# A change to a kernel

A Trainium2 kernel in raw Bass. Each change is traced through the code before it is run; then its result is given, and at the end why.

## The inputs

The reference program's inputs, by name, type and shape:

~~~text
x: float32 [4, 1024, 256]
ctx_1024: float32 [4, 64, 256]
mask_BxSxS2_ik1: int32 [4, 1024, 64]
L0_xattn_w_q: float32 [256, 256]
L0_xattn_b_q: float32 [256]
L0_xattn_w_k: float32 [256, 256]
L0_xattn_b_k: float32 [256]
L0_xattn_w_v: float32 [256, 256]
L0_xattn_b_v: float32 [256]
L0_xattn_w_o: float32 [256, 256]
L0_xattn_b_o: float32 [256]
L0_xattn_ln_gamma: float32 [256]
L0_xattn_ln_beta: float32 [256]
~~~

## The kernel

This version passes the check below. Parts that the changes do not touch are left out, as marked.

~~~python
from contextlib import ExitStack
import numpy as np
import concourse.bass as bass
from concourse import mybir
F32 = mybir.dt.float32
F32R = mybir.dt.float32r
I32 = mybir.dt.int32
ALU = mybir.AluOpType
ACT = mybir.ActivationFunctionType
AX_X = mybir.AxisListType.X
P = 128
BATCHES, QUERIES, KEYS, D = 4, 1024, 64, 256
HEADS = 16
DK = D // HEADS
CHUNK = 512
TILES = CHUNK // P
PER_BATCH = QUERIES // CHUNK
CHUNKS = BATCHES * PER_BATCH
PAIRS = HEADS // 2
QUADS = 4
PC = D // P
SCALE = float(DK) ** -0.5
BIG = 2.0 ** 100
EPS = 1e-5
NQ, NM = 3, 4
BLOCKS = CHUNK // 32
IDENT, PAIR_BLOCK, HALF_BLOCK = 0, P, P + 2
SELECT = HALF_BLOCK + 4
ONES = SELECT + 4
KEY_ROWS = ONES + 32
CONSTS = KEY_ROWS + 2 * KEYS
def build(nc, xT, x, maskT, ctxT, wq, wk, wv, wo, bias_cols, bias_rows, consts, out):
    with ExitStack() as ctx:
        def sb(name, shape, dt=F32):
            return ctx.enter_context(nc.sbuf_tensor(name, shape, dt))
        def bank(name, n=1):
            return ctx.enter_context(nc.psum_tensor(name, [P, n, 512], F32))
        def sem(name):
            return ctx.enter_context(nc.semaphore(name))
        con = sb("con", [P, CONSTS])
        bcol = sb("bcol", [P, 4])
        brow = sb("brow", [P, 4, D])
        ctx_t = sb("ctx_t", [P, PC, BATCHES + 1, KEYS])
        wq_sb = sb("wq_sb", [P, PC, D])
        wk_sb = sb("wk_sb", [P, PC, D])
        wv_sb = sb("wv_sb", [P, PC, D])
        wo_sb = sb("wo_sb", [P, PC, D])
# ... lines 48 to 54 left out
        v_bd = sb("v_bd", [P, BATCHES, PAIRS, 32])
# ... lines 56 to 58 left out
        m_sb = sb("m_sb", [P, 2, 2, CHUNK], I32)
        mask = sb("mask", [P, NM, 2, CHUNK], F32R)
        q_sb = sb("q_sb", [P, NQ, 2, CHUNK])
        q_mask = sb("q_mask", [P, 2, 2, 2, CHUNK], F32R)
        nmax = sb("nmax", [P, 2, TILES, P])
        neg = sb("neg", [P, 2, CHUNK], F32R)
        probs = sb("probs", [P, 2, QUADS, CHUNK])
        den_t = sb("den_t", [P, BLOCKS, 32])
        rec_t = sb("rec_t", [P, BLOCKS, 2])
        rec = sb("rec", [P, CHUNK])
        cn = sb("cn", [P, 2, 2, CHUNK])
        x_sb = sb("x_sb", [P, 3, TILES, D])
        res = sb("res", [P, 2, TILES, D])
        stat = sb("stat", [P, 2, TILES, 6])
        mv = sb("mv", [P, 2, TILES, 2])
        veps = sb("veps", [P, 2, TILES])
        rstd = sb("rstd", [P, 2, TILES])
        nmean = sb("nmean", [P, 2, TILES])
        shift = sb("shift", [P, 2, TILES])
        half_neg = sb("half_neg", [P, TILES])
        y = sb("y", [P, 2, TILES, D])
        ps_s = bank("ps_s", 4)
        ps_c = bank("ps_c")
        ps_d = bank("ps_d")
        ps_w = bank("ps_w", 2)
        in_con, in_ctx, in_wk, in_wq, in_wv, in_wo, in_rows, in_bias = (sem(n) for n in (
            "in_con", "in_ctx", "in_wk", "in_wq", "in_wv", "in_wo", "in_rows", "in_bias"))
        in_xt = [sem(f"in_xt{i}") for i in range(2)]
        in_mask = [sem(f"in_mask{i}") for i in range(2)]
        in_x = [sem(f"in_x{i}") for i in range(3)]
        k_done, v_done, q_done, max_done, turn_done = (sem(n) for n in (
            "k_done", "v_done", "q_done", "max_done", "turn_done"))
        s_done, pv_done, pd_done, o_done = sem("s_done"), sem("pv_done"), sem("pd_done"), sem("o_done")
        wqh_done, const_done, kid_done, xh_done, qe_done = (sem(n) for n in (
            "wqh_done", "const_done", "kid_done", "xh_done", "qe_done"))
        e_done, neg_done, y_done = sem("e_done"), sem("neg_done"), sem("y_done")
        wql_done, kt_done, vbd_done, nm_done = (sem(n) for n in ("wql_done", "kt_done", "vbd_done", "nm_done"))
        dent_done, rect_done, rec_done, cn_done = (sem(n) for n in ("dent_done", "rect_done", "rec_done", "cn_done"))
        res_done, bn_done, mv_done = sem("res_done"), sem("bn_done"), sem("mv_done")
        last_gam_done, last_bet_done = sem("last_gam_done"), sem("last_bet_done")
        fill_done, khalf_done, kpair_done, xl_done, mask_done, xb_done = (sem(n) for n in (
            "fill_done", "khalf_done", "kpair_done", "xl_done", "mask_done", "xb_done"))
        ln_done, gam_done, bet_done = sem("ln_done"), sem("gam_done"), sem("bet_done")
        mk_in = [sem(f"mk_in{i}") for i in range(2)]
        q_in = [[sem(f"q_in{j}_{i}") for i in range(2)] for j in range(2)]
        stored = [sem(f"stored{i}") for i in range(2)]
        LAST = CHUNKS - 1
        GROUPS = 2 * CHUNKS
        HALVES = 2 * TILES
        def rows(half):
            return slice(64 * half, 64 * half + 64)
        def quad_rows(quad):
            return slice(32 * quad, 32 * quad + 32)
        def query_bank(c, j):
            return ps_s[:, j] if c == 0 else ps_s[:, 0] if (c, j) == (1, 0) else ps_w[:, 0]
        def max_bank(c, i):
            return ps_s[:, 2 + i % 2] if c == 0 else ps_w[:, 1]
        def value_bank(b):
            return (ps_c, ps_d)[b // 2]
        def out_bank(c, i):
            n = 2 * c + i - (2 * LAST - 3)
            return ps_w[:, n % 2 if n >= 0 else 0]
        def y_of(c):
            return xt_sb[:, c % 2].rearrange("p a (t d) -> p (a t) d", d=D) if c == LAST else y[:, c % 2]
        def new_batch(step):
            return step // 2 + 1 if step % 2 == 0 and step // 2 + 1 < BATCHES else None
        block = ctx.enter_context(nc.Block())
        @block.sync
        def _(sp):
            def load_xt(c):
                if c >= 2:
                    sp.wait_ge(xl_done, c - 1)
                    sp.wait_ge(xh_done, c - 1)
                sp.dma_start(xt_sb[:, c % 2], xT[c]).then_inc(in_xt[c % 2], 16)
            def load_mask(c):
                if c >= 2:
                    sp.wait_ge(mask_done, c - 1)
                for a in range(2):
                    sp.dma_start(m_sb[:, c % 2, a], maskT[c, 32 * a:32 * a + 32].unsqueeze(0)
                                 .to_broadcast([QUADS, 32, CHUNK])).then_inc(in_mask[c % 2], 16)
            def load_x(c):
                if c >= 3:
                    sp.wait_ge(res_done, 2 * (c - 2))
                sp.dma_start(x_sb[:, c % 3], x[c]).then_inc(in_x[c % 3], 16)
            def copy_mask(c):
                sp.wait_ge(mask_done, c + 1)
                if c >= 2:
                    sp.wait_ge(max_done, HALVES * (c - 1))
                for quad in range(QUADS):
                    r = quad_rows(quad)
                    sp.dma_start(q_mask[r, c % 2, 1 - quad // 2].bitcast(F32),
                                 mask[r, c % NM, quad % 2].bitcast(F32).unsqueeze(1).to_broadcast([32, 2, CHUNK])
                                 ).then_inc(mk_in[c % 2], 16)
            def copy_queries(c, j):
                sp.wait_ge(qe_done, 2 * c + j + 1)
                if c >= 2:
                    sp.wait_ge(max_done, HALVES * (c - 1))
                for half in range(2):
                    sp.dma_start(q_mask[rows(half), c % 2, half, j].bitcast(F32), q_sb[rows(half), c % NQ, j]
                                 ).then_inc(q_in[j][c % 2], 16)
            def store(c):
                sp.wait_ge(bet_done, 2 * (c + 1))
                sp.dma_start(out[c], y_of(c)).then_inc(stored[c % 2], 16)
            def store_half(c, i):
                if (c, i) == (LAST - 1, 0):
                    sp.wait_ge(bet_done, 2 * c + 1)
                elif c == LAST - 1:
                    sp.wait_ge(last_bet_done, 1)
                else:
                    sp.wait_ge(last_bet_done, 1 + 2 * (i + 1))
                two = slice(2 * i, 2 * i + 2)
                sp.dma_start(out[c, :, two], y_of(c)[:, two]).then_inc(stored[c % 2], 16)
            sp.dma_start(wq_sb[:], wq).then_inc(in_wq, 16)
            load_xt(0)
            load_mask(0)
            load_xt(1)
            sp.dma_start(wv_sb[:], wv).then_inc(in_wv, 16)
            load_mask(1)
            sp.dma_start(brow[:], bias_rows.to_broadcast([P, 4, D])).then_inc(in_rows, 16)
            copy_mask(0)
            load_mask(2)
            load_xt(2)
            copy_queries(0, 0)
            copy_mask(1)
            copy_queries(0, 1)
            load_xt(3)
            load_mask(3)
            sp.dma_start(wo_sb[:], wo).then_inc(in_wo, 16)
            load_x(0)
            copy_queries(1, 0)
            copy_queries(1, 1)
            load_x(1)
            load_x(2)
            for s in range(CHUNKS):
# ... lines 193 to 202 left out
                    copy_queries(s + 2, 0)
                    copy_queries(s + 2, 1)
            store(LAST - 2)
            for c, i in ((LAST - 1, 1), (LAST - 1, 0), (LAST, 0), (LAST, 1)):
                store_half(c, i)
            for c in (LAST - 1, LAST):
                sp.wait_ge(stored[c % 2], 16 * (c // 2 + 2))
        @block.tensor
        def _(pe):
# ... lines 212 to 247 left out
            def max_scores(c, i):
# ... lines 249 to 251 left out
                    pe.wait_ge(mk_in[c % 2], 16 * QUADS * (c // 2 + 1))
                    pe.wait_ge(khalf_done, 4 * (b + 1))
                    pe.wait_ge(kid_done, 2 if b == 0 else 4)
                if t == 0:
                    pe.wait_ge(q_in[j][c % 2], 16 * 2 * (c // 2 + 1))
                if c == 0:
                    if i >= 2:
                        pe.wait_ge(nm_done, i - 1)
# ... lines 260 to 269 left out
            def turn_max(c):
                pe.wait_ge(nm_done, HALVES * (c + 1))
                if c == 0:
                    pe.wait_ge(in_con, 16)
                    pe.wait_ge(kt_done, 2)
                for t in range(TILES):
                    mm = pe.transpose(ps_w[:, 1, t * P:(t + 1) * P], nmax[:, c % 2, t], con[:, IDENT:IDENT + P])
                mm.then_inc(turn_done, 1)
# ... lines 278 to 303 left out
            def values(c, j):
                g = 2 * c + j
                b = c // PER_BATCH
                if g == 0:
                    pe.wait_ge(vbd_done, 5)
                else:
                    pe.wait_ge(cn_done, g)
                for quad in range(QUADS):
                    pe.wait_ge(e_done, QUADS * g + quad + 1)
                    mm = pe.matmul(ps_c[quad_rows(quad), 0], v_bd[:, b, QUADS * j + quad], probs[:, g % 2, quad],
                                   start=True, stop=True)
                mm.then_inc(pv_done, 1)
                for quad in range(QUADS):
                    mm = pe.matmul(ps_d[quad_rows(quad), 0], con[:, ONES:ONES + 32], probs[:, g % 2, quad],
                                   start=True, stop=True)
                mm.then_inc(pd_done, 1)
            def output(c, i, t):
                if t == 0:
                    if (c, i) == (0, 0):
                        pe.wait_ge(in_wo, 16)
# ... lines 324 to 331 left out
                    else:
                        pe.wait_ge(res_done, n - 1)
                for j in range(PC):
                    mm = pe.matmul(out_bank(c, i)[:, t * 256:t * 256 + 256],
                                   cn[:, c % 2, j, (2 * i + t) * P:(2 * i + t + 1) * P], wo_sb[:, j],
                                   start=j == 0, stop=j == PC - 1)
                if t == 1:
                    mm.then_inc(o_done, 1)
            project_keys()
            project_queries(0, 0)
            project_queries(0, 1)
            project_values(0)
# ... lines 344 to 355 left out
            for s in range(CHUNKS):
# ... lines 357 to 374 left out
                scores(s, 1)
                if front < CHUNKS:
                    max_scores(front, 4)
                if s >= 1:
                    output(s - 1, 0, 0)
                if front < CHUNKS:
                    max_scores(front, 5)
                if s >= 1:
                    output(s - 1, 0, 1)
                if front < CHUNKS:
                    max_scores(front, 6)
                values(s, 0)
                if front < CHUNKS:
                    max_scores(front, 7)
                if ahead < CHUNKS:
                    project_queries(ahead, 1)
                if front < CHUNKS:
                    turn_max(front)
            for t in range(2):
                output(LAST - 1, 1, t)
            values(LAST, 1)
            for i in range(2):
                for t in range(2):
                    output(LAST, i, t)
        @block.scalar
        def _(act):
            def high_x(c):
                act.wait_ge(in_xt[c % 2], 16 * (c // 2 + 1))
                if c >= 2:
                    act.wait_ge(q_done, 2 * (c - 1))
                act.activation(xt_h[:, c % 2], xt_sb[:, c % 2], ACT.Copy).then_inc(xh_done, 1)
            def queries_out(c, j):
                act.wait_ge(q_done, 2 * c + j + 1)
                if c >= NQ:
                    act.wait_ge(s_done, PAIRS * (c - NQ + 1))
                    act.wait_ge(max_done, HALVES * (c - NQ + 1))
                act.activation(q_sb[:, c % NQ, j], query_bank(c, j), ACT.Identity,
                               bias=bcol[:, j:j + 1]).then_inc(qe_done, 1)
            def identity_rows(slot):
                for half in range(2):
                    other = rows(1 - half)
                    act.activation(k_half[other, slot, half].rearrange("p j h k -> p (j h) k"),
                                   con[other, IDENT + 64 * (1 - half):IDENT + 64 * (1 - half) + KEYS].unsqueeze(1)
                                   .to_broadcast([64, 8, KEYS]), ACT.Copy).then_inc(kid_done, 1)
            def exponentials(c, j):
                g = 2 * c + j
                if g >= 2:
                    act.wait_ge(pd_done, g - 1)
                for quad in range(QUADS):
                    act.wait_ge(s_done, QUADS * g + quad + 1)
                    act.activation(probs[:, g % 2, quad], ps_s[:, quad], ACT.Exp).then_inc(e_done, 1)
            def negative_max(c):
                act.wait_ge(turn_done, c + 1)
                if c >= 2:
                    act.wait_ge(s_done, PAIRS * (c - 1))
                act.activation(neg[:, c % 2], ps_w[:, 1], ACT.Copy).then_inc(neg_done, 1)
            def normalised(c, order=range(TILES)):
                act.wait_ge(ln_done, 4 * (c + 1))
                if c >= 2:
                    act.wait_ge(stored[c % 2], 16 * (c // 2))
                for t in order:
                    act.activation(y[:, c % 2, t], res[:, c % 2, t], ACT.Identity, bias=shift[:, c % 2, t:t + 1],
                                   scale=rstd[:, c % 2, t:t + 1]).then_inc(y_done, 1)
            act.dma_start(wk_sb[:], wk).then_inc(in_wk, 16)
            act.dma_start(ctx_t[:], ctxT).then_inc(in_ctx, 16)
            act.dma_start(con[:], consts).then_inc(in_con, 16)
            act.dma_start(bcol[:], bias_cols).then_inc(in_bias, 16)
            act.wait_ge(in_wq, 16)
            act.activation(wq_h[:], wq_sb[:], ACT.Copy).then_inc(wqh_done, 1)
            high_x(0)
            act.wait_ge(in_con, 16)
            identity_rows(0)
            act.wait_ge(in_bias, 16)
            queries_out(0, 0)
            high_x(1)
            queries_out(0, 1)
            act.activation(key_rows[:], con[:, KEY_ROWS:KEY_ROWS + 2 * KEYS].rearrange("p (a k) -> p a k", a=2)
                           .unsqueeze(2).to_broadcast([P, 2, 2, KEYS]), ACT.Copy).then_inc(const_done, 1)
# ... lines 453 to 459 left out
            for s in range(CHUNKS):
# ... lines 461 to 464 left out
                    queries_out(s + 2, 0)
                if s == 0:
                    identity_rows(1)
                if s == LAST:
                    normalised(s - 2)
                exponentials(s, 1)
                if 2 <= s < LAST:
                    normalised(s - 2)
                if s + 2 < CHUNKS:
                    queries_out(s + 2, 1)
                if s + 1 < CHUNKS:
                    negative_max(s + 1)
            normalised(LAST - 1, (2, 3, 0, 1))
        @block.vector
        def _(dve):
            def low_x(c):
                dve.wait_ge(xh_done, c + 1)
                dve.tensor_tensor(xt_l[:, c % 2], xt_sb[:, c % 2], xt_h[:, c % 2].bitcast(F32),
                                  ALU.subtract).then_inc(xl_done, 1)
# ... lines 484 to 513 left out
            def divide(c, j):
                g = 2 * c + j
                dve.wait_ge(pd_done, g + 1)
                dve.transpose(den_t[:].rearrange("p b r -> p (b r)"), ps_d[:, 0]).then_inc(dent_done, 1)
                dve.wait_ge(dent_done, g + 1)
                dve.reciprocal(rec_t[:], den_t[:, :, 0:2]).then_inc(rect_done, 1)
                dve.wait_ge(rect_done, g + 1)
# ... lines 521 to 525 left out
                dve.wait_ge(pv_done, g + 1)
                if c >= 2:
                    dve.wait_ge(o_done, 2 * (c - 1))
                dve.tensor_tensor(cn[:, c % 2, j], ps_c[:, 0], rec[:], ALU.mult).then_inc(cn_done, 1)
            def residual(c, i):
                dve.wait_ge(o_done, 2 * c + i + 1)
                dve.wait_ge(xb_done, c + 1)
                if c >= 2:
                    dve.wait_ge(y_done, TILES * (c - 1))
                two = slice(2 * i, 2 * i + 2)
                dve.tensor_tensor(res[:, c % 2, two], out_bank(c, i).rearrange("p (t d) -> p t d", t=2),
                                  x_sb[:, c % 3, two], ALU.add).then_inc(res_done, 1)
            def moments(c, i):
                n = 2 * c + i + 1
                dve.wait_ge(res_done, n)
                if c >= 2:
                    dve.wait_ge(ln_done, 4 * (c - 1))
                for t in (2 * i, 2 * i + 1):
                    dve.bn_stats(stat[:, c % 2, t], res[:, c % 2, t]).then_inc(bn_done, 1)
                dve.wait_ge(bn_done, 2 * n)
                for t in (2 * i, 2 * i + 1):
                    dve.bn_aggr(mv[:, c % 2, t], stat[:, c % 2, t]).then_inc(mv_done, 1)
            def affine():
                c, two = LAST - 1, slice(2, 4)
                dve.wait_ge(y_done, TILES * c + 2)
                dve.tensor_tensor(y[:, c % 2, two], y[:, c % 2, two], brow[:, 2].unsqueeze(1).to_broadcast([P, 2, D]),
                                  ALU.mult).then_inc(last_gam_done, 1)
                dve.wait_ge(last_gam_done, 1)
                dve.tensor_tensor(y[:, c % 2, two], y[:, c % 2, two], brow[:, 3].unsqueeze(1).to_broadcast([P, 2, D]),
                                  ALU.add).then_inc(last_bet_done, 1)
            def centred(i):
                c = LAST
                dve.wait_ge(mv_done, TILES * c + 2 * i + 2)
                for t in (2 * i, 2 * i + 1):
                    dve.scalar_tensor_tensor(y_of(c)[:, t], res[:, c % 2, t], mv[:, c % 2, t, 0:1], brow[:, 2],
                                             ALU.subtract, ALU.mult).then_inc(last_gam_done, 1)
            def scaled(i):
                c = LAST
                dve.wait_ge(ln_done, 4 * c + 2 * (i + 1))
                dve.wait_ge(last_gam_done, 1 + 2 * (i + 1))
                for t in (2 * i, 2 * i + 1):
                    dve.scalar_tensor_tensor(y_of(c)[:, t], y_of(c)[:, t], rstd[:, c % 2, t:t + 1], brow[:, 3],
                                             ALU.mult, ALU.add).then_inc(last_bet_done, 1)
            dve.wait_ge(wqh_done, 1)
            dve.tensor_tensor(wq_l[:], wq_sb[:], wq_h[:].bitcast(F32), ALU.subtract).then_inc(wql_done, 1)
            low_x(0)
            dve.wait_ge(k_done, 1)
            dve.wait_ge(in_con, 16)
            dve.wait_ge(in_bias, 16)
            for j in range(2):
                dve.tensor_scalar(kt[:, j], ps_w[:, 1, j * 256:j * 256 + 256].rearrange("p (b k) -> p b k", k=KEYS),
                                  bcol[:, 2 + j:3 + j], SCALE, ALU.add, ALU.mult).then_inc(kt_done, 1)
            first_half_keys()
            low_x(1)
            for i in range(HALVES):
                maxima(0, i)
            value_blocks()
            for s in range(CHUNKS):
# ... lines 584 to 594 left out
                    maxima(front, 3)
                if s >= 1:
                    divide(s - 1, 1)
                if front < CHUNKS:
                    maxima(front, 4)
                    maxima(front, 5)
                if s >= 1:
                    residual(s - 1, 0)
                if front < CHUNKS:
                    maxima(front, 6)
                if s >= 1:
                    moments(s - 1, 0)
                if front < CHUNKS:
                    maxima(front, 7)
                divide(s, 0)
            residual(LAST - 1, 1)
            moments(LAST - 1, 1)
            divide(LAST, 1)
            affine()
            dve.wait_ge(xl_done, CHUNKS)
            residual(LAST, 0)
            moments(LAST, 0)
# ... lines 617 to 623 left out
        def _(pool):
            def low_x(c):
                pool.wait_ge(xh_done, c + 1)
                pool.wait_ge(xl_done, c)
                pool.wait_ge(q_done, 2 * (c - 1))
                pool.tensor_tensor(xt_l[:, c % 2], xt_sb[:, c % 2], xt_h[:, c % 2].bitcast(F32),
                                   ALU.subtract).then_inc(xl_done, 1)
            def mask_values(c):
                pool.wait_ge(in_mask[c % 2], 32 * (c // 2 + 1))
                if c >= NM:
                    pool.wait_ge(s_done, PAIRS * (c - NM + 1))
                    pool.wait_ge(max_done, HALVES * (c - NM + 1))
                pool.tensor_scalar(mask[:, c % NM], m_sb[:, c % 2], 0.0, -BIG,
                                   ALU.is_equal, ALU.mult).then_inc(mask_done, 1)
# ... lines 638 to 650 left out
            def pair_keys(j):
                pool.tensor_tensor(k_pair[:, :, j], kt[:, j].unsqueeze(2).to_broadcast([P, BATCHES, 2, KEYS]),
                                   con[:, PAIR_BLOCK:PAIR_BLOCK + 2].unsqueeze(1).unsqueeze(3)
                                   .to_broadcast([P, BATCHES, 2, KEYS]), ALU.mult).then_inc(kpair_done, 1)
            def with_bias(c):
                pool.wait_ge(in_x[c % 3], 16 * (c // 3 + 1))
                pool.tensor_tensor(x_sb[:, c % 3], x_sb[:, c % 3],
                                   brow[:, 1].unsqueeze(1).to_broadcast([P, TILES, D]), ALU.add).then_inc(xb_done, 1)
            def deviations(c):
                i = c % 2
                pool.wait_ge(mv_done, TILES * (c + 1))
                if c >= 2:
                    pool.wait_ge(y_done, TILES * (c - 1))
                pool.tensor_scalar(veps[:, i], mv[:, i, :, 1], EPS, 1.0, ALU.add, ALU.mult).then_inc(ln_done, 1)
                pool.tensor_scalar(nmean[:, i], mv[:, i, :, 0], -1.0, 0.0, ALU.mult, ALU.add).then_inc(ln_done, 1)
                pool.wait_ge(ln_done, 4 * c + 2)
                pool.tensor_tensor(rstd[:, i], veps[:, i], half_neg[:], ALU.pow).then_inc(ln_done, 1)
                pool.wait_ge(ln_done, 4 * c + 3)
                pool.tensor_tensor(shift[:, i], nmean[:, i], rstd[:, i], ALU.mult).then_inc(ln_done, 1)
            def last_deviations(k):
                c, two = LAST, slice(2 * k, 2 * k + 2)
                i = c % 2
                pool.wait_ge(mv_done, TILES * c + 2 * k + 2)
                pool.tensor_scalar(veps[:, i, two], mv[:, i, two, 1], EPS, 1.0, ALU.add, ALU.mult).then_inc(ln_done, 1)
                pool.wait_ge(ln_done, 4 * c + 2 * k + 1)
                pool.tensor_tensor(rstd[:, i, two], veps[:, i, two], half_neg[:, two], ALU.pow).then_inc(ln_done, 1)
            def affine(c, i):
                two = slice(2 * i, 2 * i + 2)
                pool.wait_ge(y_done, TILES * (c + 1) if c == LAST - 1 else TILES * c + 2 * i + 2)
                pool.tensor_tensor(y[:, c % 2, two], y[:, c % 2, two], brow[:, 2].unsqueeze(1).to_broadcast([P, 2, D]),
                                   ALU.mult).then_inc(gam_done, 1)
                pool.wait_ge(gam_done, 2 * c + i + 1)
                pool.tensor_tensor(y[:, c % 2, two], y[:, c % 2, two], brow[:, 3].unsqueeze(1).to_broadcast([P, 2, D]),
                                   ALU.add).then_inc(bet_done, 1)
            pool.memset(nmax[:], 0.0).then_inc(fill_done, 1)
            pool.memset(v_bd[:], 0.0).then_inc(fill_done, 1)
            pool.memset(half_neg[:], -0.5).then_inc(fill_done, 1)
            mask_values(0)
            mask_values(1)
            pool.wait_ge(in_con, 16)
            pool.wait_ge(kt_done, 2)
            pair_keys(0)
            pair_keys(1)
            mask_values(2)
            low_x(2)
            pool.wait_ge(in_rows, 16)
            pool.wait_ge(fill_done, 3)
            for s in range(CHUNKS):
# ... lines 699 to 709 left out
                    mask_values(s + 3)
            affine(LAST - 2, 0)
            affine(LAST - 2, 1)
            deviations(LAST - 1)
            affine(LAST - 1, 0)
            last_deviations(0)
            last_deviations(1)
def kernel(x, ctx_1024, mask_BxSxS2_ik1, L0_xattn_w_q, L0_xattn_b_q, L0_xattn_w_k, L0_xattn_b_k, L0_xattn_w_v,
           L0_xattn_b_v, L0_xattn_w_o, L0_xattn_b_o, L0_xattn_ln_gamma, L0_xattn_ln_beta):
    import concourse.bacc as bacc
    from concourse.bass_utils import run_bass_kernel_spmd
    x, ctx, mask = (np.asarray(a) for a in (x, ctx_1024, mask_BxSxS2_ik1))
    def weight(w):
        return np.ascontiguousarray(np.asarray(w).T.reshape(PC, P, D).transpose(1, 0, 2))
    chunks = x.reshape(CHUNKS, CHUNK, D)
    consts = np.zeros((P, CONSTS), np.float32)
# ... lines 726 to 734 left out
        for h in range(2):
            for quad in range(QUADS):
                consts[32 * quad + 2 * j + h, SELECT + 2 * j + h] = 1
    arrays = {
        "xT": np.ascontiguousarray(chunks.transpose(0, 2, 1).reshape(CHUNKS, PC, P, CHUNK).transpose(0, 2, 1, 3)),
        "x": np.ascontiguousarray(chunks.reshape(CHUNKS, TILES, P, D).transpose(0, 2, 1, 3)),
        "maskT": np.ascontiguousarray(mask.reshape(CHUNKS, CHUNK, KEYS).transpose(0, 2, 1)),
        "ctxT": np.ascontiguousarray(
            ctx[[*range(BATCHES), 0]].transpose(2, 0, 1).reshape(PC, P, BATCHES + 1, KEYS).transpose(1, 0, 2, 3)),
        "wq": weight(L0_xattn_w_q), "wk": weight(L0_xattn_w_k),
        "wv": weight(L0_xattn_w_v), "wo": weight(L0_xattn_w_o),
        "bias_cols": np.ascontiguousarray(np.concatenate(
            [np.asarray(b).reshape(PC, P).T for b in (L0_xattn_b_q, L0_xattn_b_k)], axis=1)),
        "bias_rows": np.stack([np.asarray(b) for b in (
            L0_xattn_b_v, L0_xattn_b_o, L0_xattn_ln_gamma, L0_xattn_ln_beta)])[None],
        "consts": consts,
    }
    nc = bacc.Bacc("TRN2", target_bir_lowering=False, num_devices=1)
    args = [nc.dram_tensor(n, a.shape, mybir.dt.from_np(a.dtype), kind="ExternalInput").ap()
            for n, a in arrays.items()]
    out = nc.dram_tensor("out", (CHUNKS, P, TILES, D), F32, kind="ExternalOutput").ap()
# ... lines 756 to 759 left out
~~~

## The check

Each version is built for the chip and then run in the instruction-level simulator with its race detector on. The run must end, and the outputs must be finite and agree with the reference within bounds. A version can fail by a data race, a semaphore race, a deadlock, NaN or inf, wrong values, a read of memory that it has not written, or a refusal by the build. The simulator fills memory that was never written with NaN and refuses most reads of bytes that still belong to an earlier tile.

## Change 1, to the kernel above

~~~diff
--- before.py
+++ after.py
@@ -28,8 +28,9 @@
 SELECT = HALF_BLOCK + 4
 ONES = SELECT + 4
 KEY_ROWS = ONES + 32
-CONSTS = KEY_ROWS + 2 * KEYS
-def build(nc, xT, x, maskT, ctxT, wq, wk, wv, wo, bias_cols, bias_rows, consts, out):
+BIAS = KEY_ROWS + 2 * KEYS
+CONSTS = BIAS + 4
+def build(nc, xT, x, maskT, ctxT, wq, wk, wv, wo, bias_rows, consts, out):
     with ExitStack() as ctx:
         def sb(name, shape, dt=F32):
             return ctx.enter_context(nc.sbuf_tensor(name, shape, dt))
@@ -38,7 +39,6 @@
         def sem(name):
             return ctx.enter_context(nc.semaphore(name))
         con = sb("con", [P, CONSTS])
-        bcol = sb("bcol", [P, 4])
         brow = sb("brow", [P, 4, D])
         ctx_t = sb("ctx_t", [P, PC, BATCHES + 1, KEYS])
         wq_sb = sb("wq_sb", [P, PC, D])
@@ -77,20 +77,19 @@
         shift = sb("shift", [P, 2, TILES])
         half_neg = sb("half_neg", [P, TILES])
         y = sb("y", [P, 2, TILES, D])
-        ps_s = bank("ps_s", 4)
-        ps_c = bank("ps_c")
-        ps_d = bank("ps_d")
+        ps_s = bank("ps_s", 6)
+        ps_c, ps_d = ps_s[:, 4:5], ps_s[:, 5:6]
         ps_w = bank("ps_w", 2)
-        in_con, in_ctx, in_wk, in_wq, in_wv, in_wo, in_rows, in_bias = (sem(n) for n in (
-            "in_con", "in_ctx", "in_wk", "in_wq", "in_wv", "in_wo", "in_rows", "in_bias"))
+        in_con, in_ctx, in_wk, in_wq, in_wv, in_wo, in_rows = (sem(n) for n in (
+            "in_con", "in_ctx", "in_wk", "in_wq", "in_wv", "in_wo", "in_rows"))
         in_xt = [sem(f"in_xt{i}") for i in range(2)]
         in_mask = [sem(f"in_mask{i}") for i in range(2)]
         in_x = [sem(f"in_x{i}") for i in range(3)]
         k_done, v_done, q_done, max_done, turn_done = (sem(n) for n in (
             "k_done", "v_done", "q_done", "max_done", "turn_done"))
         s_done, pv_done, pd_done, o_done = sem("s_done"), sem("pv_done"), sem("pd_done"), sem("o_done")
-        wqh_done, const_done, kid_done, xh_done, qe_done = (sem(n) for n in (
-            "wqh_done", "const_done", "kid_done", "xh_done", "qe_done"))
+        wqh_done, const_done, kid_done, xh_done, qe_done, qdir_done = (sem(n) for n in (
+            "wqh_done", "const_done", "kid_done", "xh_done", "qe_done", "qdir_done"))
         e_done, neg_done, y_done = sem("e_done"), sem("neg_done"), sem("y_done")
         wql_done, kt_done, vbd_done, nm_done = (sem(n) for n in ("wql_done", "kt_done", "vbd_done", "nm_done"))
         dent_done, rect_done, rec_done, cn_done = (sem(n) for n in ("dent_done", "rect_done", "rec_done", "cn_done"))
@@ -115,9 +114,17 @@
             return ps_s[:, 2 + i % 2] if c == 0 else ps_w[:, 1]
         def value_bank(b):
             return (ps_c, ps_d)[b // 2]
+        def values_bank(g):
+            return ps_s[:, 0:1] if g == GROUPS - 1 else ps_c
+        def sums_bank(g):
+            return ps_s[:, 1:2] if g == GROUPS - 1 else ps_d
         def out_bank(c, i):
             n = 2 * c + i - (2 * LAST - 3)
             return ps_w[:, n % 2 if n >= 0 else 0]
+        def tile_outputs(c, i):
+            if c == LAST:
+                return ps_s[:, 2 + 2 * i:4 + 2 * i, 0:D]
+            return out_bank(c, i).rearrange("p (t d) -> p t d", t=2)
         def y_of(c):
             return xt_sb[:, c % 2].rearrange("p a (t d) -> p (a t) d", d=D) if c == LAST else y[:, c % 2]
         def new_batch(step):
@@ -133,9 +140,9 @@
             def load_mask(c):
                 if c >= 2:
                     sp.wait_ge(mask_done, c - 1)
-                for a in range(2):
-                    sp.dma_start(m_sb[:, c % 2, a], maskT[c, 32 * a:32 * a + 32].unsqueeze(0)
-                                 .to_broadcast([QUADS, 32, CHUNK])).then_inc(in_mask[c % 2], 16)
+                for quad in range(QUADS):
+                    sp.dma_start(m_sb[quad_rows(quad), c % 2], maskT[c].rearrange("(a k) n -> k a n", a=2)
+                                 ).then_inc(in_mask[c % 2], 16)
             def load_x(c):
                 if c >= 3:
                     sp.wait_ge(res_done, 2 * (c - 2))
@@ -160,33 +167,30 @@
                 sp.wait_ge(bet_done, 2 * (c + 1))
                 sp.dma_start(out[c], y_of(c)).then_inc(stored[c % 2], 16)
             def store_half(c, i):
-                if (c, i) == (LAST - 1, 0):
-                    sp.wait_ge(bet_done, 2 * c + 1)
-                elif c == LAST - 1:
-                    sp.wait_ge(last_bet_done, 1)
+                if c == LAST - 1:
+                    sp.wait_ge(bet_done, 2 * c + i + 1)
                 else:
-                    sp.wait_ge(last_bet_done, 1 + 2 * (i + 1))
+                    sp.wait_ge(last_bet_done, 2 * (i + 1))
                 two = slice(2 * i, 2 * i + 2)
                 sp.dma_start(out[c, :, two], y_of(c)[:, two]).then_inc(stored[c % 2], 16)
+            sp.dma_start(wk_sb[:], wk).then_inc(in_wk, 16)
             sp.dma_start(wq_sb[:], wq).then_inc(in_wq, 16)
             load_xt(0)
             load_mask(0)
             load_xt(1)
             sp.dma_start(wv_sb[:], wv).then_inc(in_wv, 16)
+            copy_mask(0)
             load_mask(1)
             sp.dma_start(brow[:], bias_rows.to_broadcast([P, 4, D])).then_inc(in_rows, 16)
-            copy_mask(0)
+            load_xt(2)
+            copy_mask(1)
+            copy_queries(1, 0)
+            copy_queries(1, 1)
             load_mask(2)
-            load_xt(2)
-            copy_queries(0, 0)
-            copy_mask(1)
-            copy_queries(0, 1)
             load_xt(3)
+            load_x(0)
             load_mask(3)
             sp.dma_start(wo_sb[:], wo).then_inc(in_wo, 16)
-            load_x(0)
-            copy_queries(1, 0)
-            copy_queries(1, 1)
             load_x(1)
             load_x(2)
             for s in range(CHUNKS):
@@ -203,7 +207,7 @@
                     copy_queries(s + 2, 0)
                     copy_queries(s + 2, 1)
             store(LAST - 2)
-            for c, i in ((LAST - 1, 1), (LAST - 1, 0), (LAST, 0), (LAST, 1)):
+            for c, i in ((LAST - 1, 0), (LAST, 0), (LAST, 1), (LAST - 1, 1)):
                 store_half(c, i)
             for c in (LAST - 1, LAST):
                 sp.wait_ge(stored[c % 2], 16 * (c // 2 + 2))
@@ -252,8 +256,10 @@
                     pe.wait_ge(mk_in[c % 2], 16 * QUADS * (c // 2 + 1))
                     pe.wait_ge(khalf_done, 4 * (b + 1))
                     pe.wait_ge(kid_done, 2 if b == 0 else 4)
-                if t == 0:
-                    pe.wait_ge(q_in[j][c % 2], 16 * 2 * (c // 2 + 1))
+                if t == 0 and c == 0:
+                    pe.wait_ge(qdir_done, 2 * (j + 1))
+                elif t == 0:
+                    pe.wait_ge(q_in[j][c % 2], 16 * 2 * (c // 2 + c % 2))
                 if c == 0:
                     if i >= 2:
                         pe.wait_ge(nm_done, i - 1)
@@ -306,17 +312,19 @@
                 b = c // PER_BATCH
                 if g == 0:
                     pe.wait_ge(vbd_done, 5)
+                elif g < GROUPS - 1:
+                    pe.wait_ge(cn_done, g)
                 else:
-                    pe.wait_ge(cn_done, g)
+                    pe.wait_ge(e_done, QUADS * GROUPS)
                 for quad in range(QUADS):
                     pe.wait_ge(e_done, QUADS * g + quad + 1)
-                    mm = pe.matmul(ps_c[quad_rows(quad), 0], v_bd[:, b, QUADS * j + quad], probs[:, g % 2, quad],
-                                   start=True, stop=True)
-                mm.then_inc(pv_done, 1)
-                for quad in range(QUADS):
-                    mm = pe.matmul(ps_d[quad_rows(quad), 0], con[:, ONES:ONES + 32], probs[:, g % 2, quad],
+                    mm = pe.matmul(sums_bank(g)[quad_rows(quad), 0], con[:, ONES:ONES + 32], probs[:, g % 2, quad],
                                    start=True, stop=True)
                 mm.then_inc(pd_done, 1)
+                for quad in range(QUADS):
+                    mm = pe.matmul(values_bank(g)[quad_rows(quad), 0], v_bd[:, b, QUADS * j + quad],
+                                   probs[:, g % 2, quad], start=True, stop=True)
+                mm.then_inc(pv_done, 1)
             def output(c, i, t):
                 if t == 0:
                     if (c, i) == (0, 0):
@@ -332,11 +340,21 @@
                     else:
                         pe.wait_ge(res_done, n - 1)
                 for j in range(PC):
-                    mm = pe.matmul(out_bank(c, i)[:, t * 256:t * 256 + 256],
-                                   cn[:, c % 2, j, (2 * i + t) * P:(2 * i + t + 1) * P], wo_sb[:, j],
-                                   start=j == 0, stop=j == PC - 1)
+                    mm = output_product(c, i, t, j)
                 if t == 1:
                     mm.then_inc(o_done, 1)
+            def output_product(c, i, t, j):
+                return pe.matmul(tile_outputs(c, i)[:, t],
+                                 cn[:, c % 2, j, (2 * i + t) * P:(2 * i + t + 1) * P], wo_sb[:, j],
+                                 start=j == 0, stop=j == PC - 1)
+            def last_output():
+                for j in range(PC):
+                    pe.wait_ge(cn_done, 2 * LAST + j + 1)
+                    for i in range(2):
+                        for t in range(2):
+                            mm = output_product(LAST, i, t, j)
+                        if j == PC - 1:
+                            mm.then_inc(o_done, 1)
             project_keys()
             project_queries(0, 0)
             project_queries(0, 1)
@@ -375,27 +393,25 @@
                 scores(s, 1)
                 if front < CHUNKS:
                     max_scores(front, 4)
+                if s == LAST:
+                    break
                 if s >= 1:
                     output(s - 1, 0, 0)
-                if front < CHUNKS:
-                    max_scores(front, 5)
+                max_scores(front, 5)
                 if s >= 1:
                     output(s - 1, 0, 1)
-                if front < CHUNKS:
-                    max_scores(front, 6)
+                max_scores(front, 6)
                 values(s, 0)
-                if front < CHUNKS:
-                    max_scores(front, 7)
+                max_scores(front, 7)
                 if ahead < CHUNKS:
                     project_queries(ahead, 1)
-                if front < CHUNKS:
-                    turn_max(front)
-            for t in range(2):
-                output(LAST - 1, 1, t)
+                turn_max(front)
+            values(LAST, 0)
             values(LAST, 1)
             for i in range(2):
                 for t in range(2):
-                    output(LAST, i, t)
+                    output(LAST - 1, i, t)
+            last_output()
         @block.scalar
         def _(act):
             def high_x(c):
@@ -409,7 +425,13 @@
                     act.wait_ge(s_done, PAIRS * (c - NQ + 1))
                     act.wait_ge(max_done, HALVES * (c - NQ + 1))
                 act.activation(q_sb[:, c % NQ, j], query_bank(c, j), ACT.Identity,
-                               bias=bcol[:, j:j + 1]).then_inc(qe_done, 1)
+                               bias=con[:, BIAS + j:BIAS + j + 1]).then_inc(qe_done, 1)
+            def first_queries_out(j):
+                act.wait_ge(q_done, j + 1)
+                for half in range(2):
+                    r = rows(half)
+                    act.activation(q_mask[r, 0, half, j], query_bank(0, j)[r], ACT.Identity,
+                                   bias=con[r, BIAS + j:BIAS + j + 1]).then_inc(qdir_done, 1)
             def identity_rows(slot):
                 for half in range(2):
                     other = rows(1 - half)
@@ -419,7 +441,7 @@
             def exponentials(c, j):
                 g = 2 * c + j
                 if g >= 2:
-                    act.wait_ge(pd_done, g - 1)
+                    act.wait_ge(pv_done, g - 1)
                 for quad in range(QUADS):
                     act.wait_ge(s_done, QUADS * g + quad + 1)
                     act.activation(probs[:, g % 2, quad], ps_s[:, quad], ACT.Exp).then_inc(e_done, 1)
@@ -429,24 +451,23 @@
                     act.wait_ge(s_done, PAIRS * (c - 1))
                 act.activation(neg[:, c % 2], ps_w[:, 1], ACT.Copy).then_inc(neg_done, 1)
             def normalised(c, order=range(TILES)):
-                act.wait_ge(ln_done, 4 * (c + 1))
+                act.wait_ge(ln_done, 4 * (c + 1) + (4 if c == LAST - 1 and 2 in order else 0))
                 if c >= 2:
                     act.wait_ge(stored[c % 2], 16 * (c // 2))
                 for t in order:
                     act.activation(y[:, c % 2, t], res[:, c % 2, t], ACT.Identity, bias=shift[:, c % 2, t:t + 1],
                                    scale=rstd[:, c % 2, t:t + 1]).then_inc(y_done, 1)
-            act.dma_start(wk_sb[:], wk).then_inc(in_wk, 16)
             act.dma_start(ctx_t[:], ctxT).then_inc(in_ctx, 16)
             act.dma_start(con[:], consts).then_inc(in_con, 16)
-            act.dma_start(bcol[:], bias_cols).then_inc(in_bias, 16)
             act.wait_ge(in_wq, 16)
             act.activation(wq_h[:], wq_sb[:], ACT.Copy).then_inc(wqh_done, 1)
             high_x(0)
             act.wait_ge(in_con, 16)
             identity_rows(0)
-            act.wait_ge(in_bias, 16)
+            first_queries_out(0)
+            high_x(1)
+            first_queries_out(1)
             queries_out(0, 0)
-            high_x(1)
             queries_out(0, 1)
             act.activation(key_rows[:], con[:, KEY_ROWS:KEY_ROWS + 2 * KEYS].rearrange("p (a k) -> p a k", a=2)
                            .unsqueeze(2).to_broadcast([P, 2, 2, KEYS]), ACT.Copy).then_inc(const_done, 1)
@@ -465,16 +486,15 @@
                     queries_out(s + 2, 0)
                 if s == 0:
                     identity_rows(1)
-                if s == LAST:
-                    normalised(s - 2)
                 exponentials(s, 1)
-                if 2 <= s < LAST:
+                if s >= 2:
                     normalised(s - 2)
                 if s + 2 < CHUNKS:
                     queries_out(s + 2, 1)
                 if s + 1 < CHUNKS:
                     negative_max(s + 1)
-            normalised(LAST - 1, (2, 3, 0, 1))
+            normalised(LAST - 1, (0, 1))
+            normalised(LAST - 1, (2, 3))
         @block.vector
         def _(dve):
             def low_x(c):
@@ -514,7 +534,7 @@
             def divide(c, j):
                 g = 2 * c + j
                 dve.wait_ge(pd_done, g + 1)
-                dve.transpose(den_t[:].rearrange("p b r -> p (b r)"), ps_d[:, 0]).then_inc(dent_done, 1)
+                dve.transpose(den_t[:].rearrange("p b r -> p (b r)"), sums_bank(g)[:, 0]).then_inc(dent_done, 1)
                 dve.wait_ge(dent_done, g + 1)
                 dve.reciprocal(rec_t[:], den_t[:, :, 0:2]).then_inc(rect_done, 1)
                 dve.wait_ge(rect_done, g + 1)
@@ -526,14 +546,14 @@
                 dve.wait_ge(pv_done, g + 1)
                 if c >= 2:
                     dve.wait_ge(o_done, 2 * (c - 1))
-                dve.tensor_tensor(cn[:, c % 2, j], ps_c[:, 0], rec[:], ALU.mult).then_inc(cn_done, 1)
+                dve.tensor_tensor(cn[:, c % 2, j], values_bank(g)[:, 0], rec[:], ALU.mult).then_inc(cn_done, 1)
             def residual(c, i):
                 dve.wait_ge(o_done, 2 * c + i + 1)
                 dve.wait_ge(xb_done, c + 1)
                 if c >= 2:
                     dve.wait_ge(y_done, TILES * (c - 1))
                 two = slice(2 * i, 2 * i + 2)
-                dve.tensor_tensor(res[:, c % 2, two], out_bank(c, i).rearrange("p (t d) -> p t d", t=2),
+                dve.tensor_tensor(res[:, c % 2, two], tile_outputs(c, i),
                                   x_sb[:, c % 3, two], ALU.add).then_inc(res_done, 1)
             def moments(c, i):
                 n = 2 * c + i + 1
@@ -545,14 +565,6 @@
                 dve.wait_ge(bn_done, 2 * n)
                 for t in (2 * i, 2 * i + 1):
                     dve.bn_aggr(mv[:, c % 2, t], stat[:, c % 2, t]).then_inc(mv_done, 1)
-            def affine():
-                c, two = LAST - 1, slice(2, 4)
-                dve.wait_ge(y_done, TILES * c + 2)
-                dve.tensor_tensor(y[:, c % 2, two], y[:, c % 2, two], brow[:, 2].unsqueeze(1).to_broadcast([P, 2, D]),
-                                  ALU.mult).then_inc(last_gam_done, 1)
-                dve.wait_ge(last_gam_done, 1)
-                dve.tensor_tensor(y[:, c % 2, two], y[:, c % 2, two], brow[:, 3].unsqueeze(1).to_broadcast([P, 2, D]),
-                                  ALU.add).then_inc(last_bet_done, 1)
             def centred(i):
                 c = LAST
                 dve.wait_ge(mv_done, TILES * c + 2 * i + 2)
@@ -561,20 +573,23 @@
                                              ALU.subtract, ALU.mult).then_inc(last_gam_done, 1)
             def scaled(i):
                 c = LAST
-                dve.wait_ge(ln_done, 4 * c + 2 * (i + 1))
-                dve.wait_ge(last_gam_done, 1 + 2 * (i + 1))
+                dve.wait_ge(ln_done, 4 * c + 4 + 2 * (i + 1))
+                dve.wait_ge(last_gam_done, 2 * (i + 1))
                 for t in (2 * i, 2 * i + 1):
                     dve.scalar_tensor_tensor(y_of(c)[:, t], y_of(c)[:, t], rstd[:, c % 2, t:t + 1], brow[:, 3],
                                              ALU.mult, ALU.add).then_inc(last_bet_done, 1)
+            def first_mask_values():
+                dve.wait_ge(in_mask[0], 16 * QUADS)
+                dve.tensor_scalar(mask[:, 0], m_sb[:, 0], 0.0, -BIG, ALU.is_equal, ALU.mult).then_inc(mask_done, 1)
             dve.wait_ge(wqh_done, 1)
             dve.tensor_tensor(wq_l[:], wq_sb[:], wq_h[:].bitcast(F32), ALU.subtract).then_inc(wql_done, 1)
             low_x(0)
+            first_mask_values()
             dve.wait_ge(k_done, 1)
             dve.wait_ge(in_con, 16)
-            dve.wait_ge(in_bias, 16)
             for j in range(2):
                 dve.tensor_scalar(kt[:, j], ps_w[:, 1, j * 256:j * 256 + 256].rearrange("p (b k) -> p b k", k=KEYS),
-                                  bcol[:, 2 + j:3 + j], SCALE, ALU.add, ALU.mult).then_inc(kt_done, 1)
+                                  con[:, BIAS + 2 + j:BIAS + 3 + j], SCALE, ALU.add, ALU.mult).then_inc(kt_done, 1)
             first_half_keys()
             low_x(1)
             for i in range(HALVES):
@@ -595,22 +610,23 @@
                     maxima(front, 3)
                 if s >= 1:
                     divide(s - 1, 1)
-                if front < CHUNKS:
-                    maxima(front, 4)
-                    maxima(front, 5)
+                if s == LAST:
+                    break
+                maxima(front, 4)
+                maxima(front, 5)
                 if s >= 1:
                     residual(s - 1, 0)
-                if front < CHUNKS:
-                    maxima(front, 6)
+                maxima(front, 6)
                 if s >= 1:
                     moments(s - 1, 0)
-                if front < CHUNKS:
-                    maxima(front, 7)
+                maxima(front, 7)
                 divide(s, 0)
+            divide(LAST, 0)
+            divide(LAST, 1)
+            residual(LAST - 1, 0)
+            moments(LAST - 1, 0)
             residual(LAST - 1, 1)
             moments(LAST - 1, 1)
-            divide(LAST, 1)
-            affine()
             dve.wait_ge(xl_done, CHUNKS)
             residual(LAST, 0)
             moments(LAST, 0)
@@ -629,7 +645,8 @@
                 pool.tensor_tensor(xt_l[:, c % 2], xt_sb[:, c % 2], xt_h[:, c % 2].bitcast(F32),
                                    ALU.subtract).then_inc(xl_done, 1)
             def mask_values(c):
-                pool.wait_ge(in_mask[c % 2], 32 * (c // 2 + 1))
+                pool.wait_ge(in_mask[c % 2], 16 * QUADS * (c // 2 + 1))
+                pool.wait_ge(mask_done, c)
                 if c >= NM:
                     pool.wait_ge(s_done, PAIRS * (c - NM + 1))
                     pool.wait_ge(max_done, HALVES * (c - NM + 1))
@@ -656,27 +673,29 @@
                 pool.wait_ge(in_x[c % 3], 16 * (c // 3 + 1))
                 pool.tensor_tensor(x_sb[:, c % 3], x_sb[:, c % 3],
                                    brow[:, 1].unsqueeze(1).to_broadcast([P, TILES, D]), ALU.add).then_inc(xb_done, 1)
-            def deviations(c):
+            def deviations(c, tiles=slice(0, TILES), n=None):
                 i = c % 2
-                pool.wait_ge(mv_done, TILES * (c + 1))
+                n = 4 * c if n is None else n
+                pool.wait_ge(mv_done, TILES * c + tiles.stop)
                 if c >= 2:
                     pool.wait_ge(y_done, TILES * (c - 1))
-                pool.tensor_scalar(veps[:, i], mv[:, i, :, 1], EPS, 1.0, ALU.add, ALU.mult).then_inc(ln_done, 1)
-                pool.tensor_scalar(nmean[:, i], mv[:, i, :, 0], -1.0, 0.0, ALU.mult, ALU.add).then_inc(ln_done, 1)
-                pool.wait_ge(ln_done, 4 * c + 2)
-                pool.tensor_tensor(rstd[:, i], veps[:, i], half_neg[:], ALU.pow).then_inc(ln_done, 1)
-                pool.wait_ge(ln_done, 4 * c + 3)
-                pool.tensor_tensor(shift[:, i], nmean[:, i], rstd[:, i], ALU.mult).then_inc(ln_done, 1)
+                pool.tensor_scalar(veps[:, i, tiles], mv[:, i, tiles, 1], EPS, 1.0, ALU.add, ALU.mult).then_inc(ln_done, 1)
+                pool.tensor_scalar(nmean[:, i, tiles], mv[:, i, tiles, 0], -1.0, 0.0, ALU.mult, ALU.add
+                                   ).then_inc(ln_done, 1)
+                pool.wait_ge(ln_done, n + 2)
+                pool.tensor_tensor(rstd[:, i, tiles], veps[:, i, tiles], half_neg[:, tiles], ALU.pow).then_inc(ln_done, 1)
+                pool.wait_ge(ln_done, n + 3)
+                pool.tensor_tensor(shift[:, i, tiles], nmean[:, i, tiles], rstd[:, i, tiles], ALU.mult).then_inc(ln_done, 1)
             def last_deviations(k):
                 c, two = LAST, slice(2 * k, 2 * k + 2)
                 i = c % 2
                 pool.wait_ge(mv_done, TILES * c + 2 * k + 2)
                 pool.tensor_scalar(veps[:, i, two], mv[:, i, two, 1], EPS, 1.0, ALU.add, ALU.mult).then_inc(ln_done, 1)
-                pool.wait_ge(ln_done, 4 * c + 2 * k + 1)
+                pool.wait_ge(ln_done, 4 * c + 4 + 2 * k + 1)
                 pool.tensor_tensor(rstd[:, i, two], veps[:, i, two], half_neg[:, two], ALU.pow).then_inc(ln_done, 1)
             def affine(c, i):
                 two = slice(2 * i, 2 * i + 2)
-                pool.wait_ge(y_done, TILES * (c + 1) if c == LAST - 1 else TILES * c + 2 * i + 2)
+                pool.wait_ge(y_done, TILES * c + 2 * i + 2)
                 pool.tensor_tensor(y[:, c % 2, two], y[:, c % 2, two], brow[:, 2].unsqueeze(1).to_broadcast([P, 2, D]),
                                    ALU.mult).then_inc(gam_done, 1)
                 pool.wait_ge(gam_done, 2 * c + i + 1)
@@ -685,14 +704,13 @@
             pool.memset(nmax[:], 0.0).then_inc(fill_done, 1)
             pool.memset(v_bd[:], 0.0).then_inc(fill_done, 1)
             pool.memset(half_neg[:], -0.5).then_inc(fill_done, 1)
-            mask_values(0)
-            mask_values(1)
             pool.wait_ge(in_con, 16)
             pool.wait_ge(kt_done, 2)
             pair_keys(0)
             pair_keys(1)
+            mask_values(1)
+            low_x(2)
             mask_values(2)
-            low_x(2)
             pool.wait_ge(in_rows, 16)
             pool.wait_ge(fill_done, 3)
             for s in range(CHUNKS):
@@ -710,10 +728,12 @@
                     mask_values(s + 3)
             affine(LAST - 2, 0)
             affine(LAST - 2, 1)
-            deviations(LAST - 1)
+            deviations(LAST - 1, slice(0, 2))
+            deviations(LAST - 1, slice(2, 4), 4 * LAST)
             affine(LAST - 1, 0)
             last_deviations(0)
             last_deviations(1)
+            affine(LAST - 1, 1)
 def kernel(x, ctx_1024, mask_BxSxS2_ik1, L0_xattn_w_q, L0_xattn_b_q, L0_xattn_w_k, L0_xattn_b_k, L0_xattn_w_v,
            L0_xattn_b_v, L0_xattn_w_o, L0_xattn_b_o, L0_xattn_ln_gamma, L0_xattn_ln_beta):
     import concourse.bacc as bacc
@@ -735,6 +755,7 @@
         for h in range(2):
             for quad in range(QUADS):
                 consts[32 * quad + 2 * j + h, SELECT + 2 * j + h] = 1
+    consts[:, BIAS:] = np.concatenate([np.asarray(b).reshape(PC, P).T for b in (L0_xattn_b_q, L0_xattn_b_k)], axis=1)
     arrays = {
         "xT": np.ascontiguousarray(chunks.transpose(0, 2, 1).reshape(CHUNKS, PC, P, CHUNK).transpose(0, 2, 1, 3)),
         "x": np.ascontiguousarray(chunks.reshape(CHUNKS, TILES, P, D).transpose(0, 2, 1, 3)),
@@ -743,8 +764,6 @@
             ctx[[*range(BATCHES), 0]].transpose(2, 0, 1).reshape(PC, P, BATCHES + 1, KEYS).transpose(1, 0, 2, 3)),
         "wq": weight(L0_xattn_w_q), "wk": weight(L0_xattn_w_k),
         "wv": weight(L0_xattn_w_v), "wo": weight(L0_xattn_w_o),
-        "bias_cols": np.ascontiguousarray(np.concatenate(
-            [np.asarray(b).reshape(PC, P).T for b in (L0_xattn_b_q, L0_xattn_b_k)], axis=1)),
         "bias_rows": np.stack([np.asarray(b) for b in (
             L0_xattn_b_v, L0_xattn_b_o, L0_xattn_ln_gamma, L0_xattn_ln_beta)])[None],
         "consts": consts,
~~~

### Trace

1. Hunks in the diff's order.
   - `BIAS` adds four columns to `con`; `bcol` and `in_bias` go.
   - PSUM: `ps_s` gets six banks, and `ps_c`, `ps_d` become its banks 4 and 5.
   - `qdir_done`, `values_bank`, `sums_bank` and `tile_outputs` are new.
   - SP: mask loads are four per chunk, `wk` moves here, `copy_queries(0, *)` goes, and loads and stores are reordered.
   - PE: `max_scores` waits, `values` order (sums first), the loop break at `LAST`, `last_output`.
   - ACT: `first_queries_out`, the bias source, the `pv_done` wait in `exponentials`, and `normalised` split for chunk 6.
   - DVE: banks read, `first_mask_values`, the end order, and `affine` removed.
   - Pool: `mask_values` wait, `deviations` by tiles, `ln_done` counts, `affine(LAST - 1, 1)`.
   - Host: bias columns packed into `consts`.

2. Shapes and arguments. Each bias reshaped and turned is [128, 2]; the pair is [128, 4], equal to `BIAS:CONSTS`. `arrays` without `bias_cols` gives xT, x, maskT, ctxT, wq, wk, wv, wo, bias_rows, consts: the parameter order of `build`. SBUF does not grow. PSUM is 6 + 2 = 8 banks, as before. ACT waits `in_con` before `first_queries_out`, and DVE waits it before `kt`, so the bias is loaded for both.

3. Mask load. `maskT[c]` is [64, 512]; as k a n it is [32, 2, 512], matching `m_sb[quad_rows(quad), c % 2]`. Partitions are stepped by dim 0 only. Four loads give 64 per chunk; DVE waits 64 and Pool waits `16 * QUADS * (c // 2 + 1)`.

4. Can two engines meet one `mask_done` wait? DVE makes the first increment and Pool the rest. Pool's `mask_values(1)` runs `pool.wait_ge(mask_done, c)` with c = 1 before its own increment, so value 1 can only be DVE's. `load_mask(2)` waits 1, which is exactly the DVE read of `m_sb` slot 0. `load_mask(3)` waits 2, Pool's read of slot 1.

5. SP start, any cycle? `copy_mask(0)` needs DVE's mask, after `low_x(0)`, which needs wq, xT 0 and mask 0, all issued earlier. `copy_mask(1)` needs Pool after `kt_done` 2, which needs keys: wk, ctx, con. `copy_queries(1, 1)` needs `qe_done` 4, now ahead of `load_mask(2)` and `load_xt(3)`. Pool blocks in `mask_values(2)` until then, but `low_x(2)` is ahead of it, and xT 2 is issued before. ACT's route to chunk 1's queries is partly left out; no printed line on it needs mask 2 or xT 3.

6. First queries. `q_mask[r, 0, half, j]` for r = `rows(half)` fills 64 partitions per half from the same partitions of `ps_s[:, j]`, bias from the same rows. `copy_mask` writes `1 - quad // 2`, the other half index, so the bytes are disjoint. `qdir_done` reaches 2 for j = 0 and 4 for j = 1, matching `2 * (j + 1)`. ScalarE may read PSUM and write SBUF.

7. `q_in` counts. Chunk 1: 32 * (0 + 1) = 32. Chunk 2: 32 * (1 + 0) = 32, its slot's first copies. Chunk 3: 64. Chunk 6: 96. Chunk 7: 32 * (3 + 1) = 128 after chunks 1, 3, 5, 7. All agree. Slot 0 is rewritten for chunk 2 only after `max_done` 8.

8. Does the direct wait lose cover that `q_in` gave for `queries_out(0, j)`? The old wait implied `qe_done`; the new one does not. The readers of `q_sb` slot 0 and the next writer of `ps_s[:, 0]` are in `scores` and `project_queries`, whose waits are left out. Any wait on chunk 0's `neg_done` would follow both outputs, since the Trainium skill's TensorE page calls the ScalarE queue strict FIFO. No printed line shows a gap.

9. Order inside `values`. Sums then values; `pv_done` is now the last product. `exponentials` for g waits `pv_done` g - 1, which covers group g - 2 in the same `probs` slot. `divide` waits `pd_done` before reading the sums and `pv_done` before reading the values. PE can write the values bank while DVE transposes the sums: different banks.

10. Last group. g = 15 writes sums to `ps_s` bank 1 and values to bank 0 after `e_done` 64, so every ACT read of banks 0 to 3 has ended. g = 14 uses banks 4 and 5 after `cn_done` 14, made by `divide(6, 1)`, which precedes the DVE break.

11. `last_output`. For i = 0 the tiles are banks 2 and 3; for i = 1 banks 4 and 5, each [128, 256]. j = 0 waits `cn_done` 15, after DVE read banks 4 and 5 for g = 14. Four groups are open at once, one per bank, so `start` clears no other group's bits (the PSUM page's zero region is one bank). j = 1 waits 16. `o_done` goes to 15 and 16. `residual(7, 0)` reads banks 2 and 3 while PE may write 4 and 5. Its operand spans two banks, which the advanced-details page allows on trn2.

12. Chunk 6 outputs. `out_bank(6, 0)` has n = 1, `ps_w` bank 1; `out_bank(6, 1)` has n = 2, bank 0. They follow `values(7, 1)`; DVE runs both divides, then the residuals, so `o_done` 13 and 14 come without DVE being needed. Part of `output` is left out; the printed wait is `res_done, n - 1`. `divide(7, *)` waits `o_done` 12, chunk 5's outputs, issued before these.

13. Statistics at the end. `deviations(6)` first: `mv_done` 26, `ln_done` 24 to 28, inner waits 26 and 27. Second: `mv_done` 28, n = 28, waits 30 and 31, ends at 32. `normalised` waits 28, then 32. `last_deviations` waits 33 and 35, ends at 34 and 36; `scaled` waits 34 and 36. `last_gam_done` gives 2 and 4, as `scaled` expects; `last_bet_done` 2 and 4, as the stores expect.

14. Is `rstd` slot 1 free for `last_deviations`? Pool's `affine(5, 1)` waited `y_done` 24, after ACT's reads for chunk 5. `affine(6, 0)` waits 26, `affine(6, 1)` 28, and `bet_done` reaches 13 and 14 for the two stores.

15. Does the second `normalised(6)` race with the first half store? ACT already saw `stored[0]` at 48; `store_half(6, 0)` reads tiles 0 and 1 while ACT writes 2 and 3. Final waits are 16 * 5 = 80 for both parities: three full stores and two halves each.

16. Weighing. No fault follows from the printed lines. The riskiest new access is the last output in banks 2 to 5, closed by `pe.wait_ge(e_done, QUADS * GROUPS)` and `pe.wait_ge(cn_done, 2 * LAST + j + 1)`. The remaining doubt is the left-out waits of step 8. The forecast is a pass.

Verdict before the run: it passes the check (chance of passing: 82 in 100).

### Result

The version passed the check. It also gave the right result on a Trainium2 chip.

## Why change 1 passed

A near version failed with a data race:

~~~text
PsumBankConflict: PSUM bank conflict (core 0): PE WRITE(ps_s) and the earlier Activation READ(ps_s) both use PSUM bank 1, partitions 0-31, and nothing orders them: the earlier instruction is Activation instruction #127 and engine PE is only synchronized with Activation instructions through #126.
Prior Instruction I-1586 : ACT Activation wait:S[s_done]>=62 out=[dt.float32@probs_set+2560:[[4096, 128], [1, 512]]] in=[dt.float32@ps_s_set+512:[[2048, 128], [1, 512]], 0, 1, 0] func=ActivationFunctionType.Exp  update:S[e_done]++1
[cut]
~~~

From that version to this one:

~~~diff
--- before.py
+++ after.py
@@ -78,7 +78,6 @@
         half_neg = sb("half_neg", [P, TILES])
         y = sb("y", [P, 2, TILES, D])
-        ps_s = bank("ps_s", 4)
-        ps_c = bank("ps_c")
-        ps_d = bank("ps_d")
+        ps_s = bank("ps_s", 6)
+        ps_c, ps_d = ps_s[:, 4:5], ps_s[:, 5:6]
         ps_w = bank("ps_w", 2)
         in_con, in_ctx, in_wk, in_wq, in_wv, in_wo, in_rows = (sem(n) for n in (
@@ -122,5 +121,9 @@
         def out_bank(c, i):
             n = 2 * c + i - (2 * LAST - 3)
-            return ps_s[:, 2 + i] if c == LAST else ps_w[:, n % 2 if n >= 0 else 0]
+            return ps_w[:, n % 2 if n >= 0 else 0]
+        def tile_outputs(c, i):
+            if c == LAST:
+                return ps_s[:, 2 + 2 * i:4 + 2 * i, 0:D]
+            return out_bank(c, i).rearrange("p (t d) -> p t d", t=2)
         def y_of(c):
             return xt_sb[:, c % 2].rearrange("p a (t d) -> p (a t) d", d=D) if c == LAST else y[:, c % 2]
@@ -312,4 +315,6 @@
                 elif g < GROUPS - 1:
                     pe.wait_ge(cn_done, g)
+                else:
+                    pe.wait_ge(e_done, QUADS * GROUPS)
                 for quad in range(QUADS):
                     pe.wait_ge(e_done, QUADS * g + quad + 1)
@@ -340,5 +345,5 @@
                     mm.then_inc(o_done, 1)
             def output_product(c, i, t, j):
-                return pe.matmul(out_bank(c, i)[:, t * 256:t * 256 + 256],
+                return pe.matmul(tile_outputs(c, i)[:, t],
                                  cn[:, c % 2, j, (2 * i + t) * P:(2 * i + t + 1) * P], wo_sb[:, j],
                                  start=j == 0, stop=j == PC - 1)
@@ -549,5 +554,5 @@
                     dve.wait_ge(y_done, TILES * (c - 1))
                 two = slice(2 * i, 2 * i + 2)
-                dve.tensor_tensor(res[:, c % 2, two], out_bank(c, i).rearrange("p (t d) -> p t d", t=2),
+                dve.tensor_tensor(res[:, c % 2, two], tile_outputs(c, i),
                                   x_sb[:, c % 3, two], ALU.add).then_inc(res_done, 1)
             def moments(c, i):
~~~

The easiest place to break is the last group, g = 15. `sums_bank` and `values_bank` move it from `ps_d` and `ps_c` to `ps_s` banks 1 and 0, which `act.activation(probs[:, g % 2, quad], ps_s[:, quad], ACT.Exp)` is still reading.

The loop wait `pe.wait_ge(e_done, QUADS * g + quad + 1)` is 61 for quad 0, so only the exponential of `ps_s` bank 0 is known to be over. The sums product for quad 0 writes partitions 0-31 of bank 1, while the exponential of quad 1 reads that bank.

The near version has only this wait. Its message names that pair: a PE write and Activation instruction #127, which waits `S[s_done]>=62` and reads `ps_s_set+512`. PE is synchronized only through #126, which fits `e_done` 61.

This version adds `pe.wait_ge(e_done, QUADS * GROUPS)`, 4 * 16 = 64, before the first product, so all four bank reads have ended. Groups before the last write `ps_c` and `ps_d`, which no exponential reads; there the loop wait suffices against ScalarE, and `cn_done` (for group 0 `vbd_done`) covers the DVE reads.

The rule comes from the message and from the Trainium skill's PSUM page: two engines on one bank and quadrant must be ordered.

The trace in hindsight. The forecast was right. Step 10 decided it: banks 0 and 1 are written "after `e_done` 64", recounted as 4 * 16. It did not say that the loop wait alone gives 61 for quad 0.

Step 12 is false in "come without DVE being needed": `values(LAST, 0)` precedes those outputs on PE and waits `cn_done` 14, a DVE increment, and the quoted `res_done` is DVE's too. The `cn_done` increment comes before the residuals of chunk 6 that wait on `o_done`. The `n` in the `res_done` wait is left out, so for that wait only the pass shows that there is no cycle.

Steps 5, 8 and 12 rested partly on left-out lines. The pass settles their doubts for the simulator: no deadlock and no race was reported. The correct chip result was a separate run.

To carry over. When a change moves a matmul's output into a PSUM bank that another engine reads in a per-quad loop, check that the wait before the first write covers that engine's last read of that bank, not just the read with the same quad index.
